# A change to a kernel

A Trainium2 kernel in Tile for eight cores. Each change is traced through the code before it is run; then its result is given, and at the end why.

## The inputs

The reference program's inputs, by name, type and shape, before any split over the cores:

~~~text
x: bfloat16 [1, 384, 384, 128]
L0_conv_norm_g: bfloat16 [128]
L0_conv_norm_b: bfloat16 [128]
L0_conv_Wl: bfloat16 [128, 128]
L0_conv_bl: bfloat16 [128]
L0_conv_Wlg: bfloat16 [128, 128]
L0_conv_blg: bfloat16 [128]
L0_conv_Wr: bfloat16 [128, 128]
L0_conv_br: bfloat16 [128]
L0_conv_Wrg: bfloat16 [128, 128]
L0_conv_brg: bfloat16 [128]
L0_conv_onorm_g: bfloat16 [128]
L0_conv_onorm_b: bfloat16 [128]
L0_conv_Wout: bfloat16 [128, 128]
L0_conv_bout: bfloat16 [128]
L0_conv_Wg: bfloat16 [128, 128]
L0_conv_bg: bfloat16 [128]
L1_conv_W_left: bfloat16 [128, 128]
L1_conv_b_left: bfloat16 [128]
L1_conv_W_right: bfloat16 [128, 128]
L1_conv_b_right: bfloat16 [128]
L1_conv_W_gate: bfloat16 [128, 128]
L1_conv_b_gate: bfloat16 [128]
L1_conv_W_eq: bfloat16 [128, 128]
L1_conv_b_eq: bfloat16 [128]
L1_conv_W_out: bfloat16 [128, 128]
L1_conv_b_out: bfloat16 [128]
L1_conv_ln_scale: bfloat16 [128]
L1_conv_ln_bias: bfloat16 [128]
~~~

## The kernel

This version passes the check below.

~~~python
import contextlib
from concourse import mybir
from concourse.kernels.custom_comms.operand import get_peer_info
from concourse.libnrt import PhysicalAddress, logical_to_physical_core_id
from concourse.masks import make_identity
BF = mybir.dt.bfloat16
F32 = mybir.dt.float32
I32 = mybir.dt.int32
ALU = mybir.AluOpType
ACT = mybir.ActivationFunctionType
GROUPS = [list(range(8))]
ENG = mybir.EngineType
ORDERED = {ENG.PE, ENG.Activation, ENG.DVE}
N = 384
C = 128
ROWS = 48
NB = 4
RB = 12
EPS = 1e-5
MAGIC = 0x5F3759DF
NZ = 6
def input_shard_spec():
    return {"x": (None, ("core_a", "core_b", "hbm"), None, None)}
def _pa(arm, rank):
    logical = arm.logical - arm.logical % 8 + rank
    return PhysicalAddress.from_phys(logical_to_physical_core_id(logical, arm.node_id_4), node_id=arm.node_id_4)
def _variance(E, pool, st, v, n, tag):
    d = pool.tile([128, n], F32, tag=tag + "d", name=tag + "d")
    m = pool.tile([128, n], F32, tag=tag + "m", name=tag + "m")
    E.tensor_tensor(d, st[:, :, 1], st[:, :, 4], ALU.subtract)
    E.scalar_tensor_tensor(m, st[:, :, 2], EPS * C, st[:, :, 5], ALU.add, ALU.add)
    E.scalar_tensor_tensor(d, d, 0.25, d, ALU.mult, ALU.mult)
    E.scalar_tensor_tensor(v, m, 1.0 / C, d, ALU.mult, ALU.add)
def _rsqrt(E, pool, v, rstd, n, tag):
    i = pool.tile([128, n], I32, tag=tag + "i", name=tag + "i")
    y = pool.tile([128, n], F32, tag=tag + "y", name=tag + "y")
    t = pool.tile([128, n], F32, tag=tag + "t", name=tag + "t")
    E.tensor_scalar(i, v.bitcast(I32), 1, None, ALU.logical_shift_right)
    E.tensor_scalar(y.bitcast(I32), i, -1, MAGIC, ALU.mult, ALU.add)
    for k in range(2):
        E.tensor_tensor(t, y, y, ALU.mult)
        E.scalar_tensor_tensor(t, t, -0.5, v, ALU.mult, ALU.mult)
        E.scalar_tensor_tensor(rstd if k else y, t, 1.5, y, ALU.add, ALU.mult)
def _moments(E, pool, st, nm, rstd, n, tag):
    v = pool.tile([128, n], F32, tag=tag + "v", name=tag + "v")
    E.tensor_tensor(nm, st[:, :, 1], st[:, :, 4], ALU.add)
    E.tensor_scalar(nm, nm, -0.5, None, ALU.mult)
    _variance(E, pool, st, v, n, tag)
    _rsqrt(E, pool, v, rstd, n, tag)
def kernel(tc, ins, outs):
    nc = tc.nc
    x, out = ins["x"], outs[0]
    V, S, G, T = nc.vector, nc.scalar, nc.gpsimd, nc.tensor
    NP = ROWS // 2
    with contextlib.ExitStack() as es, contextlib.ExitStack() as es_p1:
        const = es.enter_context(tc.sbuf_pool(name="const", bufs=1))
        big = es.enter_context(tc.sbuf_pool(name="big", bufs=1))
        lrp = es.enter_context(tc.sbuf_pool(name="lrp", bufs=1))
        LB = 8 * 48 * RB * 2
        L = [lrp.tile([128, 8, 3, 16, RB], BF, name=f"L{b}", offset=b * LB) for b in range(NB)]
        Rr = big.tile([128, 48, 3, 8, NB, 4], BF, name="Rr")
        sx = const.tile([128, ROWS], F32, name="sx")
        p1 = es_p1.enter_context(tc.sbuf_pool(name="p1", bufs=2, reuse_waits="tile"))
        X = [p1.tile([128, 4, 3, 128], BF, name=f"X{k}", bufs=1) for k in range(ROWS // 4)]
        def xrow(r):
            return X[r // 4][:, r % 4]
        def load_x(k):
            nc.sync.dma_start(out=X[k].rearrange("p r s c -> p r (s c)"),
                              in_=x[0, 4 * k:4 * k + 4].rearrange("r (p s) c -> p r (s c)", s=3))
        load_x(0)
        ident = const.tile([128, 128], BF, name="ident")
        make_identity(nc, ident)
        ones = const.tile([128, 1], BF, name="ones")
        V.memset(ones, 1.0)
        Wcat = const.tile([128, 512], BF, name="Wcat")
        Wout = const.tile([128, 128], BF, name="Wout")
        Wg = const.tile([128, 128], BF, name="Wg")
        Wle = const.tile([128, 128], BF, name="Wle")
        Wgate = const.tile([128, 128], BF, name="Wgate")
        WrF = const.tile([128, 128], F32, name="WrF")
        WoC = const.tile([128, 128], BF, name="WoC")
        CC = const.tile([128, 128], BF, name="CC")
        lnsb = const.tile([128, 2, 128], BF, name="lnsb")
        vec = const.tile([128, 16], F32, name="vec")
        bo, bgx, ble, bgt, b384, bout1 = (vec[:, k:k + 1] for k in range(6))
        warm = const.tile([128, 1], BF, name="warm")
        S.activation(warm, ones, ACT.Sigmoid)
        groups = [(0, 2), (2, 4), (4, 8), (8, 12), (12, 18), (18, 24), (24, 36), (36, 48)]
        gst = {}
        def group_of(r):
            return next(k for k, (a, e) in enumerate(groups) if a <= r < e)
        def stats_rows(rows):
            for r in rows:
                g = group_of(r)
                r0, r1 = groups[g]
                if g not in gst:
                    gst[g] = [p1.tile([128, 36] + k, F32, name=nme, bufs=3)
                              for nme, k in (("st", [6]), ("nm", []), ("rstd", []))]
                st, nm, rstd = gst[g]
                for s in range(3):
                    V.bn_stats(st[:, (r - r0) * 3 + s], xrow(r)[:, s])
                if r == r1 - 1:
                    nt = 3 * (r1 - r0)
                    _moments(V, p1, st[:, 0:nt], nm[:, 0:nt], rstd[:, 0:nt], nt, f"a{nt}_")
        stats_rows(range(0, 4))
        with tc.sbuf_pool(name="prep", bufs=1) as pp, tc.psum_pool(name="prepp", bufs=1) as pps:
            vrow = pp.tile([2, 128], BF, name="vrow")
            raw = pp.tile([128, 4, 128], BF, name="raw")
            brow = pp.tile([1, 4, 128], BF, name="brow")
            for k, nme in enumerate(("norm_g", "norm_b")):
                nc.scalar.dma_start(out=vrow[k:k + 1, :], in_=ins["L0_conv_" + nme][None, :])
            for k, nme in enumerate(("Wl", "Wr", "Wlg", "Wrg")):
                (nc.sync if k % 2 else nc.scalar).dma_start(out=raw[:, k], in_=ins["L0_conv_" + nme][:, :])
            for k, nme in enumerate(("bl", "br", "blg", "brg")):
                (nc.sync if k % 2 else nc.scalar).dma_start(out=brow[:, k], in_=ins["L0_conv_" + nme][None, :])
            vps = pps.tile([128, 2], BF, name="vps")
            T.transpose(vps, vrow, ident[0:2, 0:2])
            vc = pp.tile([128, 2], F32, name="vc")
            V.tensor_copy(vc, vps)
            A0 = pp.tile([128, 128], BF, name="A0")
            G.affine_select(out=A0, in_=ident, pattern=[[0, 128]], compare_op=ALU.is_gt,
                            fill=-1.0, base=127, channel_multiplier=-1)
            M = pp.tile([128, 128], BF, name="M")
            V.tensor_scalar(M, A0, vc[:, 0:1], None, ALU.mult)
            V.tensor_copy(M[:, 127:128], vc[:, 1:2])
            e127 = pp.tile([1, 128], BF, name="e127")
            V.memset(e127, 0.0)
            V.memset(e127[:, 127:128], 1.0)
            wps = pps.tile([128, 512], F32, name="wps")
            T.matmul(wps, M, raw.rearrange("c g h -> c (g h)"), start=True, stop=False)
            T.matmul(wps, e127, brow.rearrange("c g h -> c (g h)"), start=False, stop=True)
            V.tensor_copy(Wcat, wps)
        for k in range(1, ROWS // 4):
            load_x(k)
        with tc.psum_pool(name="ps1", bufs=2, reuse_waits="tile") as ps1:
            zbuf = [p1.tile([128, 6, 128], BF, name=f"z{k}", bufs=1) for k in range(NZ)]
            for zb in zbuf:
                G.memset(zb[:, :, 127:128], 1.0)
            last = {}
            def normalise(t):
                r = 2 * t
                g = group_of(r)
                st, nm, rstd = gst[g]
                z = zbuf[t % NZ]
                for k in range(6):
                    rr = r + k // 3
                    i = (rr - groups[g][0]) * 3 + k % 3
                    eng = V if t == 0 and k % 2 else G
                    inst = eng.tensor_scalar(z[:, k, 0:127], xrow(rr)[:, k % 3, 0:127],
                                             nm[:, i:i + 1], rstd[:, i:i + 1], ALU.add, ALU.mult)
                last[G] = inst
            zTs = {}
            def transpose(t):
                r = 2 * t
                z = zbuf[t % NZ]
                zfull = ps1.tile([128, 8, 128], BF, name="zps")
                zps = zfull[:, 0:6]
                sxp = zfull[:, 6:8].rearrange("p a b -> p (a b)").bitcast(F32)
                for k in range(6):
                    T.transpose(zps[:, k], z[:, k], ident)
                for k in range(6):
                    T.matmul(sxp[:, k // 3:k // 3 + 1], xrow(r + k // 3)[:, k % 3], ones,
                             start=(k % 3 == 0), stop=(k % 3 == 2))
                zTs[t] = p1.tile([128, 6, 128], BF, name="zT")
                S.copy(zTs[t], zps)
                S.copy(sx[:, r:r + 2], sxp[:, 0:2])
            def project(t, LRs):
                r = 2 * t
                zT = zTs[t]
                for q in range(2):
                    rr = r + q
                    pos = (rr % RB % 3) * 4 + rr % RB // 3
                    pr = ps1.tile([128, 3, 512], F32, name="pr")
                    for k in range(3):
                        T.matmul(pr[:, k], zT[:, 3 * q + k], Wcat, start=True, stop=True)
                    sg = p1.tile([128, 3, 256], BF, name="sg")
                    last[S] = S.activation(sg, pr[:, :, 256:512], ACT.Sigmoid)
                    last[V] = V.tensor_tensor(
                        LRs[:, :, :, :, :, pos].rearrange("p l d s h -> p s (l d) h"),
                        pr[:, :, 0:256].rearrange("p s (m h) -> p s m h", h=16),
                        sg.rearrange("p s (m h) -> p s m h", h=16), ALU.mult)
            def exchange(b, LRs):
                Rt = p1.tile([128, 8, 3, 16, RB], BF, name="Rt")
                with tc.collective(replica_groups=GROUPS, shared_outs=[Rt, L[b]], sems=2) as cc:
                    inc = [cc.remote_dma_broadcast_einops(
                        dst.rearrange("p e s h r -> p e (s h r)"),
                        LRs[:, k].rearrange("p e s h r -> p e (s h r)"),
                        remote_sem=cc.sems[k], rearrange="R p S f -> S p R f")
                        for k, dst in ((1, Rt), (0, L[b]))]
                    cc.wait_inc(cc.sems[1], inc[0], acquire=[Rt])
                    cc.wait_inc(cc.sems[0], inc[1], acquire=[L[b]])
                return Rt
            def reorder(b, Rt, late):
                for sp, E in enumerate((G, V, S)):
                    with tc.issue_after(last[E].ins) if late else contextlib.nullcontext():
                        (E.copy if E is S else E.tensor_copy)(
                            Rr[:, :, sp, :, b, :],
                            Rt[:, :, :, :, sp * 4:sp * 4 + 4].rearrange("p e s h u -> p (s h) e u"))
            LRs, Rts = {}, {}
            ahead = 4
            with tc.manual_schedule(engines=ORDERED):
                normalise(0)
                for t in range(-2, NP):
                    if t >= 0 and t % 6 == 0:
                        LRs[t // 6] = p1.tile([128, 2, 8, 3, 16, RB], BF, name="LRs")
                    upto = min(ROWS, ahead + (4 if t < 0 else 3))
                    stats_rows(range(ahead, upto))
                    ahead = upto
                    if t >= 0:
                        project(t, LRs[t // 6])
                    if 0 <= t + 1 < NP:
                        transpose(t + 1)
                    if 0 < t + 2 < NP:
                        normalise(t + 2)
                    if t >= 6 and t % 6 == 1:
                        Rts[t // 6 - 1] = exchange(t // 6 - 1, LRs[t // 6 - 1])
                    if t >= 6 and t % 6 == 5:
                        reorder(t // 6 - 1, Rts[t // 6 - 1], True)
                    if t == 9:
                        _late_weights(tc, nc, ps1, ins, ident, Wout, Wg, Wle, Wgate, WrF, WoC, CC, lnsb,
                                      bo, bgx, ble, bgt, b384, bout1)
            Rts[NB - 1] = exchange(NB - 1, LRs[NB - 1])
            reorder(NB - 1, Rts[NB - 1], False)
        es_p1.close()
        with tc.sbuf_pool(name="p2", bufs=2, reuse_waits="tile") as p2, \
                tc.psum_pool(name="ps2", bufs=1, reuse_waits="tile") as ps2:
            crs, css, stats, xrs, subs = {}, {}, {}, {}, {}
            P = [{} for _ in range(ROWS // 2)]
            def bank2():
                return ps2.tile([128, 2, 512], F32, name="mm", bufs=3)
            def einsum_group(b, i):
                if i == 0:
                    css[b] = p2.tile([128, 8, RB, 3, 16], BF, name="cs", bufs=1)
                sp, half = i // 2, i % 2
                ep = bank2()
                for hl in range(8):
                    h = half * 8 + hl
                    for s in range(3):
                        T.matmul(ep[:, hl // 4, hl % 4 * 96:hl % 4 * 96 + 96],
                                 Rr[:, s * 16 + h, sp].rearrange("p e b u -> p (e b u)"),
                                 L[b][:, :, s, h, :], start=(s == 0), stop=(s == 2))
                for c in range(2):
                    dst = css[b][:, :, :, sp, half * 8 + c * 4:half * 8 + c * 4 + 4].rearrange("p d r l -> p (d r) l")
                    src = ep[:, c, 0:384].rearrange("p (l f) -> p f l", l=4)
                    (V.tensor_copy if (b == 0 and c) else S.copy)(dst, src)
            def core_exchange(b):
                cs = css[b]
                cr = p2.tile([128, 8, RB, 3, 16], BF, name="cr", bufs=3)
                with tc.collective(replica_groups=GROUPS, shared_outs=[cr], sems=1) as cc:
                    inc = cc.remote_dma_broadcast_einops(
                        cr.rearrange("p d r s h -> p d (r s h)"),
                        cs.rearrange("p d r s h -> p d (r s h)"),
                        remote_sem=cc.sems[0], rearrange="R p S f -> S p R f")
                    cc.wait_inc(cc.sems[0], inc, acquire=[cr])
                crs[b] = cr
                stats[b] = (p2.tile([128, RB * 3, 6], F32, name="st2"),
                            p2.tile([128, RB * 3], F32, name="nm2"),
                            p2.tile([128, RB * 3], F32, name="rstd2"))
            def core_stats(b, sub):
                st, nm, rstd = stats[b]
                for t in range(sub * 12, sub * 12 + 12):
                    V.bn_stats(st[:, t], crs[b][:, :, t // 3, t % 3, :])
                w = slice(sub * 12, sub * 12 + 12)
                _moments(V, p2, st[:, w], nm[:, w], rstd[:, w], 12, "b")
            def where(t):
                k = t // 2
                return k // 3, k % 3, t % 2
            def load(k):
                b, sub = k // 3, k % 3
                xrs[k] = p2.tile([128, 4, 3, 128], BF, name="xr", bufs=3)
                i0 = RB * b + sub
                nc.sync.dma_start(out=xrs[k].rearrange("p r s c -> p r (s c)"),
                                  in_=x[0, i0:i0 + 10:3].rearrange("r (p s) c -> p r (s c)", s=3))
            def mm(W, rhs):
                ps = bank2()
                for q in range(2):
                    T.matmul(ps[:, q, 0:N], W, rhs[:, q], start=True, stop=True)
                return ps
            def stage_a(t):
                b, sub, rp = where(t)
                d = P[t]
                xps = ps2.tile([128, 2, 3, 128], BF, name="tp", bufs=2)
                for q in range(2):
                    for s in range(3):
                        T.transpose(xps[:, q, s], xrs[t // 2][:, rp * 2 + q, s], ident)
                d["xT"] = xT = p2.tile([128, 2, N], BF, name="xT", bufs=6)
                S.activation(xT, xps.rearrange("h q s p -> h q (s p)"), ACT.Identity, bias=bout1)
            def stage_g0(t):
                d = P[t]
                gp = mm(Wg, d["xT"])
                d["g"] = p2.tile([128, 2, N], BF, name="g_", bufs=5)
                S.activation(d["g"], gp[:, :, 0:N], ACT.Sigmoid, bias=bgx)
            def stage_n(t):
                b, sub, rp = where(t)
                st, nm, rstd = stats[b]
                P[t]["n"] = n_ = p2.tile([128, 2, 3, 128], BF, name="n_", bufs=3)
                for q in range(2):
                    pos = sub * 4 + rp * 2 + q
                    for s in range(3):
                        i = pos * 3 + s
                        G.tensor_scalar(n_[:, q, s].rearrange("p (e h) -> p e h", e=8), crs[b][:, :, pos, s, :],
                                        nm[:, i:i + 1], rstd[:, i:i + 1], ALU.add, ALU.mult)
            def stage_b(t):
                n_ = P[t]["n"]
                nps = ps2.tile([128, 2, 3, 128], BF, name="tp", bufs=2)
                for q in range(2):
                    for s in range(3):
                        T.transpose(nps[:, q, s], n_[:, q, s], ident)
                P[t]["nT"] = p2.tile([128, 2, N], BF, name="nT")
                S.copy(P[t]["nT"], nps.rearrange("h q s p -> h q (s p)"))
            def stage_c(t):
                d = P[t]
                zo = mm(Wout, d["nT"])
                d["sz"] = p2.tile([128, 2], F32, name="sz", bufs=3)
                d["zg"] = p2.tile([128, 2, N], BF, name="zg", bufs=7)
                for q in range(2):
                    V.scalar_tensor_tensor(d["zg"][:, q], zo[:, q, 0:N], bo, d["g"][:, q], ALU.add, ALU.mult,
                                           accum_out=d["sz"][:, q:q + 1])
                d["x1"] = p2.tile([128, 2, N], BF, name="x1", bufs=7)
                V.tensor_tensor(d["x1"], d["zg"], d["xT"], ALU.add)
            def stage_d(t):
                d = P[t]
                gt = mm(Wgate, d["x1"])
                gs = p2.tile([128, 2, N], BF, name="gs")
                S.activation(gs, gt[:, :, 0:N], ACT.Sigmoid, bias=bgt)
                le = mm(Wle, d["x1"])
                rsp = le[:, 1, N:N + 2]
                b, sub, rp = where(t)
                i0 = b * RB + sub + rp * 6
                T.matmul(rsp, WrF, sx[:, i0:i0 + 4:3], start=True, stop=False)
                T.matmul(rsp, WrF, d["sz"], start=False, stop=True)
                d["y"] = y = d["zg"]
                V.scalar_tensor_tensor(y, le[:, :, 0:N], ble, gs, ALU.add, ALU.mult)
                rs = p2.tile([128, 2], F32, name="rs")
                V.tensor_scalar(rs, rsp, b384, None, ALU.add)
                d["Wi"] = p2.tile([128, 2, 128], BF, name="Wi", bufs=5)
                for q in range(2):
                    V.tensor_scalar(d["Wi"][:, q], WoC, rs[:, q:q + 1], None, ALU.mult)
            def finals(t):
                d = P[t]
                fin = bank2()
                for q in range(2):
                    for s in range(3):
                        f = fin[:, q, s * 128:s * 128 + 128]
                        T.matmul(f, d["y"][:, q, s * 128:s * 128 + 128], d["Wi"][:, q], start=True, stop=False)
                        T.matmul(f, d["x1"][:, q, s * 128:s * 128 + 128], CC, start=False, stop=True)
                return fin
            def stage_e(t):
                k, rp = t // 2, t % 2
                if rp == 0:
                    subs[k] = (p2.tile([128, 6, 6], F32, name="st3"), p2.tile([128, 6], F32, name="sq"))
                st, sq = subs[k]
                fin = finals(t)
                for s in range(3):
                    V.bn_stats(st[:, rp * 3 + s], fin[:, 0, s * 128:s * 128 + 128])
                    junk = p2.tile([128, 128], BF, name="junk")
                    S.activation(junk, fin[:, 1, s * 128:s * 128 + 128], ACT.Square,
                                 accum_out=sq[:, rp * 3 + s:rp * 3 + s + 1])
            def stage_f(k):
                st, sq = subs[k]
                v = p2.tile([128, 2, 6], F32, name="v3")
                rs3 = p2.tile([128, 2, 6], F32, name="rs3")
                _variance(V, p2, st, v[:, 0], 6, "f")
                V.tensor_scalar(v[:, 1], sq, 1.0 / C, EPS, ALU.mult, ALU.add)
                _rsqrt(V, p2, v.rearrange("p a b -> p (a b)"), rs3.rearrange("p a b -> p (a b)"), 12, "f")
                subs[k] = (rs3, p2.tile([128, 12, 128], BF, name="o", bufs=3))
            def stage_g(t):
                rs3, o = subs[t // 2]
                rp = t % 2
                fin = finals(t)
                o = o[:, rp * 6:rp * 6 + 6]
                for q in range(2):
                    for s in range(3):
                        S.activation(o[:, q * 3 + s], fin[:, q, s * 128:s * 128 + 128], ACT.Copy,
                                     scale=rs3[:, q, rp * 3 + s:rp * 3 + s + 1])
                G.tensor_tensor(o, o, lnsb[:, 0:1].to_broadcast([128, 6, 128]), ALU.mult)
                G.tensor_tensor(o, o, lnsb[:, 1:2].to_broadcast([128, 6, 128]), ALU.add)
            def send(k):
                o = subs[k][1].rearrange("p (r s) c -> p r (s c)", s=3)
                b, sub = k // 3, k % 3
                if k % 2:
                    land = lrp.tile([128, 7, 4, N], BF, name=f"land{k}", offset=0)
                else:
                    land = p2.tile([128, 7, 4, N], BF, name="land", bufs=1)
                def rows(r):
                    i0 = ROWS * r + RB * b + sub
                    return out[0, i0:i0 + 10:3].rearrange("u (p s) c -> p u (s c)", s=3)
                with tc.collective(replica_groups=GROUPS, shared_outs=[land], sems=1, stream="land",
                                   alternate_barrier_sems=True) as cc:
                    for arm in tc.SwitchCoreId([mybir.EngineType.Pool, mybir.EngineType.SP], n=128):
                        me = arm.logical % 8
                        if me == 0:
                            cc.wait_entry_barrier(synchronizes=[land])
                            total = sum(bin(get_peer_info(_pa(arm, r), arm.pa).peer_dma_mask).count("1")
                                        for r in range(1, 8))
                            cc.wait_inc(cc.sems[0], total, acquire=[land])
                            nc.sync.dma_start(out=rows(0), in_=o)
                            for r in range(1, 8):
                                nc.sync.dma_start(out=rows(r), in_=land[:, r - 1])
                        else:
                            peer = get_peer_info(arm.pa, _pa(arm, 0))
                            cc.remote_dma(land[:, me - 1], o, remote_sem=cc.sems[0],
                                          pid=peer.peer_pid, routing_id=peer.peer_routing_id,
                                          dma_engine_mask=peer.peer_dma_mask)
            LEAD = 4
            load(0)
            load(1)
            load(2)
            with tc.manual_schedule(engines=ORDERED):
                for i in range(6):
                    einsum_group(0, i)
                core_exchange(0)
                stage_a(0)
                for t in range(LEAD):
                    stage_a(t + 1) if t + 1 < LEAD else None
                    stage_g0(t) if t + 1 < LEAD else None
                for i in range(6):
                    einsum_group(1, i)
                core_exchange(1)
                core_stats(0, 0)
                stage_n(0)
                core_stats(0, 1)
                for t in range(NP + 8):
                    if 7 <= t < NP + 7:
                        stage_g(t - 7)
                    if 4 <= t < NP + 4:
                        stage_e(t - 4)
                    if t >= 6 and t % 2 == 0 and t // 2 - 3 < 12:
                        stage_f(t // 2 - 3)
                    if 3 <= t < NP + 3:
                        stage_d(t - 3)
                    if 1 <= t < NP + 1:
                        stage_c(t - 1)
                    if t < NP:
                        stage_b(t)
                    if t + 1 < NP:
                        stage_n(t + 1)
                    if t + LEAD - 1 < NP:
                        stage_g0(t + LEAD - 1)
                    if t + LEAD < NP:
                        stage_a(t + LEAD)
                        if t % 2 == 1 and (t + LEAD) // 2 + 1 < 12:
                            load((t + LEAD) // 2 + 1)
                    if t < 6:
                        einsum_group(2 + t // 3, t % 3 * 2)
                        einsum_group(2 + t // 3, t % 3 * 2 + 1)
                    if t == 3:
                        core_exchange(2)
                    if t == 6:
                        core_exchange(3)
                    if t % 2 == 0 and t // 2 + 2 < 12:
                        core_stats((t // 2 + 2) // 3, (t // 2 + 2) % 3)
                    if t >= 9 and t % 2 == 1:
                        send((t - 9) // 2)
def _late_weights(tc, nc, pps, ins, ident, Wout, Wg, Wle, Wgate, WrF, WoC, CC, lnsb,
                  bo, bgx, ble, bgt, b384, bout1):
    V, T = nc.vector, nc.tensor
    with tc.sbuf_pool(name="prep2", bufs=1) as pp:
        cols = ("L0_conv_onorm_g", "L0_conv_onorm_b", "L0_conv_bout", "L0_conv_bg", "L1_conv_b_left",
                "L1_conv_b_right", "L1_conv_b_gate", "L1_conv_b_eq", "L1_conv_b_out")
        vrow = pp.tile([9, 128], BF, name="vrow2")
        for k, nme in enumerate(cols):
            nc.sync.dma_start(out=vrow[k:k + 1, :], in_=ins[nme][None, :])
        w5 = pp.tile([128, 7, 128], BF, name="w5")
        for k, nme in enumerate(("L0_conv_Wout", "L0_conv_Wg", "L1_conv_W_left", "L1_conv_W_eq",
                                 "L1_conv_W_gate", "L1_conv_W_out", "L1_conv_W_right")):
            nc.sync.dma_start(out=w5[:, k], in_=ins[nme][:, :])
        lnrow = pp.tile([1, 2, 128], BF, name="lnrow")
        nc.sync.dma_start(out=lnrow[:, 0], in_=ins["L1_conv_ln_scale"][None, :])
        nc.sync.dma_start(out=lnrow[:, 1], in_=ins["L1_conv_ln_bias"][None, :])
        psb = pps.tile([128, 8, 128], BF, name="zps").rearrange("p a b -> p (a b)")
        ps = psb.bitcast(F32)
        T.transpose(psb[:, 0:9], vrow, ident[0:9, 0:9])
        vb = pp.tile([128, 9], BF, name="vb")
        V.tensor_copy(vb, psb[:, 0:9])
        vc = pp.tile([128, 9], F32, name="vc2")
        V.tensor_copy(vc, vb)
        og, ob, bout0, bg0, bl1, br1, bgate1, beq1, bo1 = (vc[:, k:k + 1] for k in range(9))
        onesr = pp.tile([1, 128], BF, name="onesr")
        V.memset(onesr, 1.0)
        T.matmul(ps[:, 256:512], onesr, lnrow.rearrange("a b c -> a (b c)"), start=True, stop=True)
        V.tensor_copy(lnsb, ps[:, 256:512].rearrange("p (b c) -> p b c", b=2))
        V.tensor_scalar(Wout, w5[:, 0], og, None, ALU.mult)
        V.tensor_copy(Wg, w5[:, 1])
        V.tensor_tensor(Wle, w5[:, 2], w5[:, 3], ALU.add)
        V.tensor_copy(Wgate, w5[:, 4])
        V.tensor_copy(WrF, w5[:, 6])
        for k, (W, j) in enumerate(((w5[:, 0], 1), (Wg, 8), (Wle, 8), (Wgate, 8))):
            T.matmul(ps[:, 64 + k:65 + k], W, vb[:, j:j + 1], start=True, stop=True)
        V.tensor_tensor(bo, ps[:, 64:65], bout0, ALU.add)
        V.tensor_tensor(bgx, bg0, ps[:, 65:66], ALU.subtract)
        V.tensor_tensor(ble, bl1, beq1, ALU.add)
        V.tensor_tensor(ble, ble, ps[:, 66:67], ALU.subtract)
        V.tensor_tensor(bgt, bgate1, ps[:, 67:68], ALU.subtract)
        V.tensor_scalar(b384, br1, float(N), None, ALU.mult)
        V.tensor_copy(bout1, bo1)
        V.tensor_scalar(CC, ident, -1.0 / C, None, ALU.add)
        woT = pp.tile([128, 128], BF, name="woT")
        T.transpose(psb[:, 0:128], w5[:, 5], ident)
        V.tensor_copy(woT, psb[:, 0:128])
        T.matmul(ps[:, 128:256], woT, CC, start=True, stop=True)
        V.tensor_copy(WoC, ps[:, 128:256])
~~~

## The check

Each version is built for the chip and then run in the instruction-level simulator with its race detector on. The run must end, and the outputs must be finite and agree with the reference within bounds. A version can fail by a data race, a semaphore race, a deadlock, NaN or inf, wrong values, a read of memory that it has not written, or a refusal by the build. The simulator fills memory that was never written with NaN and refuses most reads of bytes that still belong to an earlier tile. Tile gives a tile its slot at its first write; tiles of one tag take their slots in the order in which the code first writes them, while other ready work may be reordered; a deadlock over slots is found when the kernel is built.

## Change 1, to the kernel above

~~~diff
--- before.py
+++ after.py
@@ -27,26 +27,42 @@
 def _variance(E, pool, st, v, n, tag):
     d = pool.tile([128, n], F32, tag=tag + "d", name=tag + "d")
     m = pool.tile([128, n], F32, tag=tag + "m", name=tag + "m")
-    E.tensor_tensor(d, st[:, :, 1], st[:, :, 4], ALU.subtract)
-    E.scalar_tensor_tensor(m, st[:, :, 2], EPS * C, st[:, :, 5], ALU.add, ALU.add)
-    E.scalar_tensor_tensor(d, d, 0.25, d, ALU.mult, ALU.mult)
-    E.scalar_tensor_tensor(v, m, 1.0 / C, d, ALU.mult, ALU.add)
+    return [
+        lambda: E.tensor_tensor(d, st[:, :, 1], st[:, :, 4], ALU.subtract),
+        lambda: E.scalar_tensor_tensor(m, st[:, :, 2], EPS * C, st[:, :, 5], ALU.add, ALU.add),
+        lambda: E.scalar_tensor_tensor(d, d, 0.25, d, ALU.mult, ALU.mult),
+        lambda: E.scalar_tensor_tensor(v, m, 1.0 / C, d, ALU.mult, ALU.add),
+    ]
 def _rsqrt(E, pool, v, rstd, n, tag):
     i = pool.tile([128, n], I32, tag=tag + "i", name=tag + "i")
     y = pool.tile([128, n], F32, tag=tag + "y", name=tag + "y")
     t = pool.tile([128, n], F32, tag=tag + "t", name=tag + "t")
-    E.tensor_scalar(i, v.bitcast(I32), 1, None, ALU.logical_shift_right)
-    E.tensor_scalar(y.bitcast(I32), i, -1, MAGIC, ALU.mult, ALU.add)
-    for k in range(2):
-        E.tensor_tensor(t, y, y, ALU.mult)
-        E.scalar_tensor_tensor(t, t, -0.5, v, ALU.mult, ALU.mult)
-        E.scalar_tensor_tensor(rstd if k else y, t, 1.5, y, ALU.add, ALU.mult)
+    def newton(out):
+        return [
+            lambda: E.tensor_tensor(t, y, y, ALU.mult),
+            lambda: E.scalar_tensor_tensor(t, t, -0.5, v, ALU.mult, ALU.mult),
+            lambda: E.scalar_tensor_tensor(out, t, 1.5, y, ALU.add, ALU.mult),
+        ]
+    return [
+        lambda: E.tensor_scalar(i, v.bitcast(I32), 1, None, ALU.logical_shift_right),
+        lambda: E.tensor_scalar(y.bitcast(I32), i, -1, MAGIC, ALU.mult, ALU.add),
+    ] + newton(y) + newton(rstd)
 def _moments(E, pool, st, nm, rstd, n, tag):
     v = pool.tile([128, n], F32, tag=tag + "v", name=tag + "v")
-    E.tensor_tensor(nm, st[:, :, 1], st[:, :, 4], ALU.add)
-    E.tensor_scalar(nm, nm, -0.5, None, ALU.mult)
-    _variance(E, pool, st, v, n, tag)
-    _rsqrt(E, pool, v, rstd, n, tag)
+    steps = _variance(E, pool, st, v, n, tag)
+    return steps[:1] + [lambda: E.tensor_tensor(nm, st[:, :, 1], st[:, :, 4], ALU.add)] + steps[1:] + [
+        lambda: E.tensor_scalar(nm, nm, -0.5, None, ALU.mult)] + _rsqrt(E, pool, v, rstd, n, tag)
+def _weave(main, chain):
+    main, chain = list(main), list(chain)
+    n, done = len(main), 0
+    for k, one in enumerate(main):
+        one()
+        upto = -(-len(chain) * (k + 1) // n)
+        for step in chain[done:upto]:
+            step()
+        done = upto
+    for step in chain[done:]:
+        step()
 def kernel(tc, ins, outs):
     nc = tc.nc
     x, out = ins["x"], outs[0]
@@ -85,24 +101,33 @@
         bo, bgx, ble, bgt, b384, bout1 = (vec[:, k:k + 1] for k in range(6))
         warm = const.tile([128, 1], BF, name="warm")
         S.activation(warm, ones, ACT.Sigmoid)
-        groups = [(0, 2), (2, 4), (4, 8), (8, 12), (12, 18), (18, 24), (24, 36), (36, 48)]
+        groups = [(0, 2), (2, 4), (4, 8)] + [(8, 12)] + [(a, a + 6) for a in range(12, ROWS, 6)]
         gst = {}
         def group_of(r):
             return next(k for k, (a, e) in enumerate(groups) if a <= r < e)
         def stats_rows(rows):
+            main, chain = [], []
             for r in rows:
                 g = group_of(r)
                 r0, r1 = groups[g]
                 if g not in gst:
-                    gst[g] = [p1.tile([128, 36] + k, F32, name=nme, bufs=3)
+                    gst[g] = [p1.tile([128, 18] + k, F32, name=nme, bufs=4)
                               for nme, k in (("st", [6]), ("nm", []), ("rstd", []))]
                 st, nm, rstd = gst[g]
                 for s in range(3):
-                    V.bn_stats(st[:, (r - r0) * 3 + s], xrow(r)[:, s])
+                    main.append(lambda o=st[:, (r - r0) * 3 + s], i=xrow(r)[:, s]: V.bn_stats(o, i))
                 if r == r1 - 1:
                     nt = 3 * (r1 - r0)
-                    _moments(V, p1, st[:, 0:nt], nm[:, 0:nt], rstd[:, 0:nt], nt, f"a{nt}_")
-        stats_rows(range(0, 4))
+                    chain += _moments(V, p1, st[:, 0:nt], nm[:, 0:nt], rstd[:, 0:nt], nt, f"a{nt}_")
+            return main, chain
+        for rows in (range(0, 2), range(2, 4)):
+            main, chain = stats_rows(rows)
+            if rows[0] == 0:
+                _weave(main, [])
+                first = chain
+            else:
+                _weave(main, first)
+                first = chain
         with tc.sbuf_pool(name="prep", bufs=1) as pp, tc.psum_pool(name="prepp", bufs=1) as pps:
             vrow = pp.tile([2, 128], BF, name="vrow")
             raw = pp.tile([128, 4, 128], BF, name="raw")
@@ -132,6 +157,7 @@
             V.tensor_copy(Wcat, wps)
         for k in range(1, ROWS // 4):
             load_x(k)
+        late = _late_loads(nc, p1, ins)
         with tc.psum_pool(name="ps1", bufs=2, reuse_waits="tile") as ps1:
             zbuf = [p1.tile([128, 6, 128], BF, name=f"z{k}", bufs=1) for k in range(NZ)]
             for zb in zbuf:
@@ -166,6 +192,9 @@
                 S.copy(sx[:, r:r + 2], sxp[:, 0:2])
             def project(t, LRs):
                 r = 2 * t
+                todo = []
+                def gated(o, a, g):
+                    last[V] = V.tensor_tensor(o, a, g, ALU.mult)
                 zT = zTs[t]
                 for q in range(2):
                     rr = r + q
@@ -175,10 +204,14 @@
                         T.matmul(pr[:, k], zT[:, 3 * q + k], Wcat, start=True, stop=True)
                     sg = p1.tile([128, 3, 256], BF, name="sg")
                     last[S] = S.activation(sg, pr[:, :, 256:512], ACT.Sigmoid)
-                    last[V] = V.tensor_tensor(
-                        LRs[:, :, :, :, :, pos].rearrange("p l d s h -> p s (l d) h"),
-                        pr[:, :, 0:256].rearrange("p s (m h) -> p s m h", h=16),
-                        sg.rearrange("p s (m h) -> p s m h", h=16), ALU.mult)
+                    lin = pr[:, :, 0:256]
+                    if q:
+                        lin = p1.tile([128, 3, 256], BF, name="lin")
+                        S.copy(lin, pr[:, :, 0:256])
+                    todo.append(lambda o=LRs[:, :, :, :, :, pos].rearrange("p l d s h -> p s (l d) h"),
+                                a=lin.rearrange("p s (m h) -> p s m h", h=16),
+                                g=sg.rearrange("p s (m h) -> p s m h", h=16): gated(o, a, g))
+                return todo
             def exchange(b, LRs):
                 Rt = p1.tile([128, 8, 3, 16, RB], BF, name="Rt")
                 with tc.collective(replica_groups=GROUPS, shared_outs=[Rt, L[b]], sems=2) as cc:
@@ -197,30 +230,31 @@
                             Rr[:, :, sp, :, b, :],
                             Rt[:, :, :, :, sp * 4:sp * 4 + 4].rearrange("p e s h u -> p (s h) e u"))
             LRs, Rts = {}, {}
-            ahead = 4
+            ahead, chain = 4, first
             with tc.manual_schedule(engines=ORDERED):
                 normalise(0)
                 for t in range(-2, NP):
                     if t >= 0 and t % 6 == 0:
                         LRs[t // 6] = p1.tile([128, 2, 8, 3, 16, RB], BF, name="LRs")
-                    upto = min(ROWS, ahead + (4 if t < 0 else 3))
-                    stats_rows(range(ahead, upto))
+                    upto = min(ROWS, ahead + (4 if t < 0 else 2))
+                    main, chain_next = stats_rows(range(ahead, upto))
                     ahead = upto
                     if t >= 0:
-                        project(t, LRs[t // 6])
+                        main += project(t, LRs[t // 6])
                     if 0 <= t + 1 < NP:
                         transpose(t + 1)
+                    _weave(main, chain)
+                    chain = chain_next
                     if 0 < t + 2 < NP:
                         normalise(t + 2)
                     if t >= 6 and t % 6 == 1:
                         Rts[t // 6 - 1] = exchange(t // 6 - 1, LRs[t // 6 - 1])
                     if t >= 6 and t % 6 == 5:
                         reorder(t // 6 - 1, Rts[t // 6 - 1], True)
-                    if t == 9:
-                        _late_weights(tc, nc, ps1, ins, ident, Wout, Wg, Wle, Wgate, WrF, WoC, CC, lnsb,
-                                      bo, bgx, ble, bgt, b384, bout1)
-            Rts[NB - 1] = exchange(NB - 1, LRs[NB - 1])
-            reorder(NB - 1, Rts[NB - 1], False)
+                Rts[NB - 1] = exchange(NB - 1, LRs[NB - 1])
+                _late_weights(nc, p1, ps1, late, ident, Wout, Wg, Wle, Wgate, WrF, WoC, CC, lnsb,
+                              bo, bgx, ble, bgt, b384, bout1)
+                reorder(NB - 1, Rts[NB - 1], False)
         es_p1.close()
         with tc.sbuf_pool(name="p2", bufs=2, reuse_waits="tile") as p2, \
                 tc.psum_pool(name="ps2", bufs=1, reuse_waits="tile") as ps2:
@@ -256,12 +290,14 @@
                 stats[b] = (p2.tile([128, RB * 3, 6], F32, name="st2"),
                             p2.tile([128, RB * 3], F32, name="nm2"),
                             p2.tile([128, RB * 3], F32, name="rstd2"))
-            def core_stats(b, sub):
+            dve, chains = [], []
+            def core_stats(b, lo, hi):
                 st, nm, rstd = stats[b]
-                for t in range(sub * 12, sub * 12 + 12):
-                    V.bn_stats(st[:, t], crs[b][:, :, t // 3, t % 3, :])
-                w = slice(sub * 12, sub * 12 + 12)
-                _moments(V, p2, st[:, w], nm[:, w], rstd[:, w], 12, "b")
+                main = [lambda t=t: V.bn_stats(st[:, t], crs[b][:, :, t // 3, t % 3, :]) for t in range(lo, hi)]
+                return main
+            def core_moments(b, lo, hi):
+                st, nm, rstd = stats[b]
+                return _moments(V, p2, st[:, lo:hi], nm[:, lo:hi], rstd[:, lo:hi], hi - lo, "b")
             def where(t):
                 k = t // 2
                 return k // 3, k % 3, t % 2
@@ -314,10 +350,11 @@
                 d["sz"] = p2.tile([128, 2], F32, name="sz", bufs=3)
                 d["zg"] = p2.tile([128, 2, N], BF, name="zg", bufs=7)
                 for q in range(2):
-                    V.scalar_tensor_tensor(d["zg"][:, q], zo[:, q, 0:N], bo, d["g"][:, q], ALU.add, ALU.mult,
-                                           accum_out=d["sz"][:, q:q + 1])
+                    dve.append(lambda q=q: V.scalar_tensor_tensor(
+                        d["zg"][:, q], zo[:, q, 0:N], bo, d["g"][:, q], ALU.add, ALU.mult,
+                        accum_out=d["sz"][:, q:q + 1]))
                 d["x1"] = p2.tile([128, 2, N], BF, name="x1", bufs=7)
-                V.tensor_tensor(d["x1"], d["zg"], d["xT"], ALU.add)
+                dve.append(lambda: V.tensor_tensor(d["x1"], d["zg"], d["xT"], ALU.add))
             def stage_d(t):
                 d = P[t]
                 gt = mm(Wgate, d["x1"])
@@ -330,12 +367,12 @@
                 T.matmul(rsp, WrF, sx[:, i0:i0 + 4:3], start=True, stop=False)
                 T.matmul(rsp, WrF, d["sz"], start=False, stop=True)
                 d["y"] = y = d["zg"]
-                V.scalar_tensor_tensor(y, le[:, :, 0:N], ble, gs, ALU.add, ALU.mult)
                 rs = p2.tile([128, 2], F32, name="rs")
-                V.tensor_scalar(rs, rsp, b384, None, ALU.add)
                 d["Wi"] = p2.tile([128, 2, 128], BF, name="Wi", bufs=5)
-                for q in range(2):
-                    V.tensor_scalar(d["Wi"][:, q], WoC, rs[:, q:q + 1], None, ALU.mult)
+                dve.append(lambda: V.tensor_scalar(rs, rsp, b384, None, ALU.add))
+                dve.append(lambda: V.scalar_tensor_tensor(y, le[:, :, 0:N], ble, gs, ALU.add, ALU.mult))
+                for q in range(2):
+                    dve.append(lambda q=q: V.tensor_scalar(d["Wi"][:, q], WoC, rs[:, q:q + 1], None, ALU.mult))
             def finals(t):
                 d = P[t]
                 fin = bank2()
@@ -351,19 +388,21 @@
                     subs[k] = (p2.tile([128, 6, 6], F32, name="st3"), p2.tile([128, 6], F32, name="sq"))
                 st, sq = subs[k]
                 fin = finals(t)
-                for s in range(3):
-                    V.bn_stats(st[:, rp * 3 + s], fin[:, 0, s * 128:s * 128 + 128])
-                    junk = p2.tile([128, 128], BF, name="junk")
-                    S.activation(junk, fin[:, 1, s * 128:s * 128 + 128], ACT.Square,
-                                 accum_out=sq[:, rp * 3 + s:rp * 3 + s + 1])
+                for i in range(6):
+                    f = fin[:, i // 3, i % 3 * 128:i % 3 * 128 + 128]
+                    if rp == 0:
+                        dve.append(lambda i=i, f=f: V.bn_stats(st[:, i], f))
+                    else:
+                        junk = p2.tile([128, 128], BF, name="junk")
+                        S.activation(junk, f, ACT.Square, accum_out=sq[:, i:i + 1])
             def stage_f(k):
                 st, sq = subs[k]
                 v = p2.tile([128, 2, 6], F32, name="v3")
-                rs3 = p2.tile([128, 2, 6], F32, name="rs3")
-                _variance(V, p2, st, v[:, 0], 6, "f")
-                V.tensor_scalar(v[:, 1], sq, 1.0 / C, EPS, ALU.mult, ALU.add)
-                _rsqrt(V, p2, v.rearrange("p a b -> p (a b)"), rs3.rearrange("p a b -> p (a b)"), 12, "f")
+                rs3 = p2.tile([128, 12], F32, name="rs3")
                 subs[k] = (rs3, p2.tile([128, 12, 128], BF, name="o", bufs=3))
+                chains.extend(_variance(V, p2, st, v[:, 0], 6, "f"))
+                chains.append(lambda: V.tensor_scalar(v[:, 1], sq, 1.0 / C, EPS, ALU.mult, ALU.add))
+                chains.extend(_rsqrt(V, p2, v.rearrange("p a b -> p (a b)"), rs3, 12, "f"))
             def stage_g(t):
                 rs3, o = subs[t // 2]
                 rp = t % 2
@@ -372,7 +411,7 @@
                 for q in range(2):
                     for s in range(3):
                         S.activation(o[:, q * 3 + s], fin[:, q, s * 128:s * 128 + 128], ACT.Copy,
-                                     scale=rs3[:, q, rp * 3 + s:rp * 3 + s + 1])
+                                     scale=rs3[:, rp * 6 + q * 3 + s:rp * 6 + q * 3 + s + 1])
                 G.tensor_tensor(o, o, lnsb[:, 0:1].to_broadcast([128, 6, 128]), ALU.mult)
                 G.tensor_tensor(o, o, lnsb[:, 1:2].to_broadcast([128, 6, 128]), ALU.add)
             def send(k):
@@ -417,86 +456,96 @@
                 for i in range(6):
                     einsum_group(1, i)
                 core_exchange(1)
-                core_stats(0, 0)
+                _weave(core_stats(0, 0, 12), [])
+                _weave(core_stats(0, 12, 36), core_moments(0, 0, 12))
+                _weave([], core_moments(0, 12, 36))
                 stage_n(0)
-                core_stats(0, 1)
                 for t in range(NP + 8):
+                    nb, i = t // 6 + 1, t % 6
+                    if nb < NB and i:
+                        lo, hi = ((0, 0), (0, 9), (9, 18), (18, 27), (27, 36), (36, 36))[i]
+                        dve.extend(core_stats(nb, lo, hi))
+                        if i == 5:
+                            chains.extend(core_moments(nb, 0, 36))
+                    if 1 <= t < NP + 1:
+                        stage_c(t - 1)
+                    if 3 <= t < NP + 3:
+                        stage_d(t - 3)
+                    if t < NP:
+                        stage_b(t)
+                    if t + LEAD - 1 < NP:
+                        stage_g0(t + LEAD - 1)
+                    if t + LEAD < NP:
+                        stage_a(t + LEAD)
+                        if t % 2 == 1 and (t + LEAD) // 2 + 1 < 12:
+                            load((t + LEAD) // 2 + 1)
                     if 7 <= t < NP + 7:
                         stage_g(t - 7)
                     if 4 <= t < NP + 4:
                         stage_e(t - 4)
                     if t >= 6 and t % 2 == 0 and t // 2 - 3 < 12:
                         stage_f(t // 2 - 3)
-                    if 3 <= t < NP + 3:
-                        stage_d(t - 3)
-                    if 1 <= t < NP + 1:
-                        stage_c(t - 1)
-                    if t < NP:
-                        stage_b(t)
-                    if t + 1 < NP:
-                        stage_n(t + 1)
-                    if t + LEAD - 1 < NP:
-                        stage_g0(t + LEAD - 1)
-                    if t + LEAD < NP:
-                        stage_a(t + LEAD)
-                        if t % 2 == 1 and (t + LEAD) // 2 + 1 < 12:
-                            load((t + LEAD) // 2 + 1)
                     if t < 6:
                         einsum_group(2 + t // 3, t % 3 * 2)
                         einsum_group(2 + t // 3, t % 3 * 2 + 1)
+                    _weave(dve, chains)
+                    dve.clear()
+                    chains.clear()
+                    if t + 1 < NP:
+                        stage_n(t + 1)
                     if t == 3:
                         core_exchange(2)
                     if t == 6:
                         core_exchange(3)
-                    if t % 2 == 0 and t // 2 + 2 < 12:
-                        core_stats((t // 2 + 2) // 3, (t // 2 + 2) % 3)
                     if t >= 9 and t % 2 == 1:
                         send((t - 9) // 2)
-def _late_weights(tc, nc, pps, ins, ident, Wout, Wg, Wle, Wgate, WrF, WoC, CC, lnsb,
+def _late_loads(nc, pp, ins):
+    cols = ("L0_conv_onorm_g", "L0_conv_onorm_b", "L0_conv_bout", "L0_conv_bg", "L1_conv_b_left",
+            "L1_conv_b_right", "L1_conv_b_gate", "L1_conv_b_eq", "L1_conv_b_out")
+    vrow = pp.tile([9, 128], BF, name="vrow2", bufs=1)
+    for k, nme in enumerate(cols):
+        nc.sync.dma_start(out=vrow[k:k + 1, :], in_=ins[nme][None, :])
+    w5 = pp.tile([128, 7, 128], BF, name="w5", bufs=1)
+    for k, nme in enumerate(("L0_conv_Wout", "L0_conv_Wg", "L1_conv_W_left", "L1_conv_W_eq",
+                             "L1_conv_W_gate", "L1_conv_W_out", "L1_conv_W_right")):
+        nc.sync.dma_start(out=w5[:, k], in_=ins[nme][:, :])
+    lnrow = pp.tile([1, 2, 128], BF, name="lnrow", bufs=1)
+    nc.sync.dma_start(out=lnrow[:, 0], in_=ins["L1_conv_ln_scale"][None, :])
+    nc.sync.dma_start(out=lnrow[:, 1], in_=ins["L1_conv_ln_bias"][None, :])
+    return vrow, w5, lnrow
+def _late_weights(nc, pp, pps, late, ident, Wout, Wg, Wle, Wgate, WrF, WoC, CC, lnsb,
                   bo, bgx, ble, bgt, b384, bout1):
     V, T = nc.vector, nc.tensor
-    with tc.sbuf_pool(name="prep2", bufs=1) as pp:
-        cols = ("L0_conv_onorm_g", "L0_conv_onorm_b", "L0_conv_bout", "L0_conv_bg", "L1_conv_b_left",
-                "L1_conv_b_right", "L1_conv_b_gate", "L1_conv_b_eq", "L1_conv_b_out")
-        vrow = pp.tile([9, 128], BF, name="vrow2")
-        for k, nme in enumerate(cols):
-            nc.sync.dma_start(out=vrow[k:k + 1, :], in_=ins[nme][None, :])
-        w5 = pp.tile([128, 7, 128], BF, name="w5")
-        for k, nme in enumerate(("L0_conv_Wout", "L0_conv_Wg", "L1_conv_W_left", "L1_conv_W_eq",
-                                 "L1_conv_W_gate", "L1_conv_W_out", "L1_conv_W_right")):
-            nc.sync.dma_start(out=w5[:, k], in_=ins[nme][:, :])
-        lnrow = pp.tile([1, 2, 128], BF, name="lnrow")
-        nc.sync.dma_start(out=lnrow[:, 0], in_=ins["L1_conv_ln_scale"][None, :])
-        nc.sync.dma_start(out=lnrow[:, 1], in_=ins["L1_conv_ln_bias"][None, :])
-        psb = pps.tile([128, 8, 128], BF, name="zps").rearrange("p a b -> p (a b)")
-        ps = psb.bitcast(F32)
-        T.transpose(psb[:, 0:9], vrow, ident[0:9, 0:9])
-        vb = pp.tile([128, 9], BF, name="vb")
-        V.tensor_copy(vb, psb[:, 0:9])
-        vc = pp.tile([128, 9], F32, name="vc2")
-        V.tensor_copy(vc, vb)
-        og, ob, bout0, bg0, bl1, br1, bgate1, beq1, bo1 = (vc[:, k:k + 1] for k in range(9))
-        onesr = pp.tile([1, 128], BF, name="onesr")
-        V.memset(onesr, 1.0)
-        T.matmul(ps[:, 256:512], onesr, lnrow.rearrange("a b c -> a (b c)"), start=True, stop=True)
-        V.tensor_copy(lnsb, ps[:, 256:512].rearrange("p (b c) -> p b c", b=2))
-        V.tensor_scalar(Wout, w5[:, 0], og, None, ALU.mult)
-        V.tensor_copy(Wg, w5[:, 1])
-        V.tensor_tensor(Wle, w5[:, 2], w5[:, 3], ALU.add)
-        V.tensor_copy(Wgate, w5[:, 4])
-        V.tensor_copy(WrF, w5[:, 6])
-        for k, (W, j) in enumerate(((w5[:, 0], 1), (Wg, 8), (Wle, 8), (Wgate, 8))):
-            T.matmul(ps[:, 64 + k:65 + k], W, vb[:, j:j + 1], start=True, stop=True)
-        V.tensor_tensor(bo, ps[:, 64:65], bout0, ALU.add)
-        V.tensor_tensor(bgx, bg0, ps[:, 65:66], ALU.subtract)
-        V.tensor_tensor(ble, bl1, beq1, ALU.add)
-        V.tensor_tensor(ble, ble, ps[:, 66:67], ALU.subtract)
-        V.tensor_tensor(bgt, bgate1, ps[:, 67:68], ALU.subtract)
-        V.tensor_scalar(b384, br1, float(N), None, ALU.mult)
-        V.tensor_copy(bout1, bo1)
-        V.tensor_scalar(CC, ident, -1.0 / C, None, ALU.add)
-        woT = pp.tile([128, 128], BF, name="woT")
-        T.transpose(psb[:, 0:128], w5[:, 5], ident)
-        V.tensor_copy(woT, psb[:, 0:128])
-        T.matmul(ps[:, 128:256], woT, CC, start=True, stop=True)
-        V.tensor_copy(WoC, ps[:, 128:256])
+    vrow, w5, lnrow = late
+    psb = pps.tile([128, 8, 128], BF, name="zps").rearrange("p a b -> p (a b)")
+    ps = psb.bitcast(F32)
+    T.transpose(psb[:, 0:9], vrow, ident[0:9, 0:9])
+    vb = pp.tile([128, 9], BF, name="vb")
+    V.tensor_copy(vb, psb[:, 0:9])
+    vc = pp.tile([128, 9], F32, name="vc2")
+    V.tensor_copy(vc, vb)
+    og, ob, bout0, bg0, bl1, br1, bgate1, beq1, bo1 = (vc[:, k:k + 1] for k in range(9))
+    onesr = pp.tile([1, 128], BF, name="onesr")
+    V.memset(onesr, 1.0)
+    T.matmul(ps[:, 256:512], onesr, lnrow.rearrange("a b c -> a (b c)"), start=True, stop=True)
+    V.tensor_copy(lnsb, ps[:, 256:512].rearrange("p (b c) -> p b c", b=2))
+    V.tensor_scalar(Wout, w5[:, 0], og, None, ALU.mult)
+    V.tensor_copy(Wg, w5[:, 1])
+    V.tensor_tensor(Wle, w5[:, 2], w5[:, 3], ALU.add)
+    V.tensor_copy(Wgate, w5[:, 4])
+    V.tensor_copy(WrF, w5[:, 6])
+    for k, (W, j) in enumerate(((w5[:, 0], 1), (Wg, 8), (Wle, 8), (Wgate, 8))):
+        T.matmul(ps[:, 64 + k:65 + k], W, vb[:, j:j + 1], start=True, stop=True)
+    V.tensor_tensor(bo, ps[:, 64:65], bout0, ALU.add)
+    V.tensor_tensor(bgx, bg0, ps[:, 65:66], ALU.subtract)
+    V.tensor_tensor(ble, bl1, beq1, ALU.add)
+    V.tensor_tensor(ble, ble, ps[:, 66:67], ALU.subtract)
+    V.tensor_tensor(bgt, bgate1, ps[:, 67:68], ALU.subtract)
+    V.tensor_scalar(b384, br1, float(N), None, ALU.mult)
+    V.tensor_copy(bout1, bo1)
+    V.tensor_scalar(CC, ident, -1.0 / C, None, ALU.add)
+    woT = pp.tile([128, 128], BF, name="woT")
+    T.transpose(psb[:, 0:128], w5[:, 5], ident)
+    V.tensor_copy(woT, psb[:, 0:128])
+    T.matmul(ps[:, 128:256], woT, CC, start=True, stop=True)
+    V.tensor_copy(WoC, ps[:, 128:256])
~~~

### Trace

1. The hunks in order.
   - `_variance`, `_rsqrt` and `_moments` return lists of lambdas, and `_weave` emits a main list with a chain spread through it.
   - Phase 1 groups become 2, 2, 4, 4, then 6 rows each. Tags `st`/`nm`/`rstd` become 18 wide with `bufs=4`. `stats_rows` returns its work.
   - `_late_loads` runs early in `p1`, and `_late_weights` moves after the loop.
   - `project` defers its multiply and adds the tag `lin` for q=1.
   - `ahead` steps by 2, and each chain is emitted one trip late.
   - Phase 2: `dve`/`chains` lists, block-wide `core_moments`, `stage_e` splits by `rp`, `rs3` is flat, and the stages are reordered.

2. Do the lambdas bind late to the wrong value? `newton(out)` binds `out` per call. Loop variables go in as defaults: `lambda t=t`, `q=q`, `i=i, f=f`, `o=..., a=..., g=...`. The names `d`, `zo`, `le`, `gs`, `rs` and `y` are locals of one stage call. In `stage_f`, `st, sq` are taken before `subs[k]` is replaced. Each lambda sees its own tiles.

3. `_weave` with an empty main: n=0, the loop does not run, and the tail emits the whole chain, as `_weave([], core_moments(0, 12, 36))` needs. With main 12 and chain 14, `upto` ends at 14. No step is lost or doubled.

4. Is every phase 1 statistic written before `normalise`? The group (0,2) chain is woven with rows 2 to 3, before `normalise(0)`. The (2,4) chain is emitted at t=-2; `normalise(1)` comes at t=-1. Rows 4 to 8 are read at t=-2 with their chain at t=-1; `normalise(2)` is at t=0. Rows 12 to 18 end at t=2, chain at t=3, `normalise(6)` at t=4. The last group, 42 to 48, ends at t=17, chain at t=18, `normalise(21)` at t=19. Always one trip ahead.

5. `bufs=4` on `st`: group 6 (rows 24 to 30) first writes at t=6 over group 2's slot, last read by its chain at t=-1. Widths of 18 fit the largest group, 3*6. Closed.

6. `project`: PSUM `pr` is 3 banks times 2 slots, plus `zps` 2 banks, 8 in all. The deferred multiply of q=0 reads `pr`; q=1 reads `lin`, which `S.copy` fills before it. Can PE block on DVE in a circle? At t+1 a `pr` can wait for the DVE multiply of t, which needs matmuls and Sigmoids of t. `sg` and `lin` (two slots each) wait likewise on the earlier weave. `last[V]` is set when the lambda runs, before any `reorder` uses it. `exchange` at t%6==1 reads an `LRs` completed at the previous t%6==5 weave. Nothing circular.

7. `_late_weights` now runs inside the ordered region after t=23. Outside `_late_weights`, its outputs (`bout1`, `Wg`, `WoC`) are first read in phase 2. `vrow2`, `w5` and `lnrow` are loaded by DMA under those names first. Its `zps` tile follows the last transposes. `Rt` for block 3 reuses block 1's slot, whose `reorder` was at t=17. Fine.

8. Phase 2, producer against reader across the deferred weave. `stage_d(t-3)` reads `x1` and `sz` emitted in the weave of t-2. `stage_e(t-4)` reads `y` and `Wi` from the weave of t-1. `stage_f(0)` at t=6 reads `st` (weave of t=4) and `sq` (t=5). `stage_g(0)` at t=7 reads `rs3` from the weave at t=6. `send(0)` at t=9 follows `stage_g(1)` at t=8.

9. Layout of the last statistic: `rp==0` puts six `bn_stats` in `st`, `rp==1` six Square sums in `sq`. `v[:, 0]` and `v[:, 1]` flatten to 0..5 and 6..11, and the scale index is `rp * 6 + q * 3 + s`. Squares without a mean suit rows already centred by `CC`. The indices agree.

10. PSUM `mm`, three slots: a steady trip writes zo, gt, le, gp, fin(g), fin(e). Does gp deadlock on zo, whose DVE reader is emitted later? In DVE order zo's readers come before anything needing fin(e), behind only earlier-trip work, `core_stats` and steps of `chains`. fin(g) and fin(e) wait at most for ACT reading gt, its first job of the trip, and for DVE reading zo and le, which the already issued matmuls feed. The next le waits for fin(e)'s reader, in the earlier weave. At t<6 the two einsum tiles wait on gp and fin(g), read by ACT. No cycle.

11. SBUF ring depths: `zg(t-1)` and `x1(t-1)` are written in the weave of t over t-8, last used by `stage_g(t-8)` at t-1. `Wi(t-3)` reuses `Wi(t-8)`, likewise done. `sz(t-1)` reuses `sz(t-4)`, read at t-1. `xT(t+4)` replaces `xT(t-2)` and `g_` replaces g(t-2), both read in the weave of t-1. All close.

12. `cs` has `bufs=1`: einsum(3,0) at t=3 needs `core_exchange(2)`, emitted later in that trip. ACT waits for Pool; Pool's `stage_n(4)` needs only `cr[0]`, pre-loop moments and the slot of `n_(1)`, read by PE at t=1. The exchange needs the copies of t=0..2. No return edge.

13. Block statistics: block 1 gets 9 `bn_stats` at t=1..4 and its chain at t=5, woven before `stage_n(6)`. `core_exchange(2)` at t=3 precedes its stats at t=7; block 3's exchange at t=6 precedes t=13. `st2` for block 2 reuses block 0's slot, last used at t=4.

14. Tag "b" now holds widths 12, 24 and 36; Tile sizes a slot to the largest. Phase 2 bytes at 32-byte padding: cs, cr, xr, xT, g_, n_, nT, zg, x1, gs, Wi, o, land total 128512; small tiles 6016, of which "b" is 6*2*160=1920; L and Rr 73728; const 4160. The sum is 212416. The Trainium skill leaves 224-16 KiB, about 208 KiB. It fits by about 400. Phase 1 sums to about 197 KB.

15. Weighing: no unwritten read, cycle or index fault was found. The riskiest new access is PE's gp write, should it take zo's slot, before zo's deferred reader is emitted; `_weave(dve, chains)` puts that reader ahead of all DVE work depending on later matmuls. The remaining doubt is the narrow SBUF margin. The forecast is a pass.

Verdict before the run: it passes the check (chance of passing: 77 in 100).

### Result

The version passed the check.

## Why change 1 passed

A near version read memory that it had not written, or went out of bounds:

~~~text
concourse.bass_interp.WorkerFailure: Worker process crashed during simulation: 1 (exit code 1), 2 (exit code 1), 3 (exit code 1), 4 (exit code 1), 5 (exit code 1), 6 (exit code 1), 7 (exit code 1), 8 (exit code 1)
Worker 1 raised RuntimeError: Attempt to read data for sbuf tensor st_296 (id: 71) accessed memory that's partially uninitialized
(The other workers' errors are in this exception's `raised`, and on stderr.)
~~~

From that version to this one:

~~~diff
--- before.py
+++ after.py
@@ -128,5 +128,5 @@
             else:
                 _weave(main, first)
-                _weave([], chain)
+                first = chain
         with tc.sbuf_pool(name="prep", bufs=1) as pp, tc.psum_pool(name="prepp", bufs=1) as pps:
             vrow = pp.tile([2, 128], BF, name="vrow")
@@ -231,5 +231,5 @@
                             Rt[:, :, :, :, sp * 4:sp * 4 + 4].rearrange("p e s h u -> p (s h) e u"))
             LRs, Rts = {}, {}
-            ahead, chain = 4, []
+            ahead, chain = 4, first
             with tc.manual_schedule(engines=ORDERED):
                 normalise(0)
@@ -244,6 +244,4 @@
                     if 0 <= t + 1 < NP:
                         transpose(t + 1)
-                    if t == -2:
-                        chain, chain_next = chain_next, []
                     _weave(main, chain)
                     chain = chain_next
~~~

Each moments chain opens with `E.tensor_tensor(d, st[:, :, 1], st[:, :, 4], ALU.subtract)`, which reads every column of its group. It must therefore not be woven with the `bn_stats` that fill that group. `_weave` keeps the order inside each of its two lists, but it spreads the chain through the main list by count alone and looks at no dependence between them. In the loop, `_weave(main, chain)` followed by `chain = chain_next` holds each new chain for one trip. At t=-2, `ahead, chain = 4, first` supplies the chain of rows 2 to 4, whose statistics are already emitted.

The near version added `if t == -2:` with `chain, chain_next = chain_next, []`, so the chain of rows 4 to 8 joined its own 12 `bn_stats`. With 14 steps over 12, `upto` is ceil(14/12) = 2 after the first `bn_stats`. The subtract, and then the add into `nm`, read 12 columns when one was written. The message reports a partially uninitialized `st_296`. No other chain of the near version is woven with the `bn_stats` of its own group, so this is the `st` tile of rows 4 to 8. In the passing version this chain runs at t=-1, and `normalise(2)` reads its result at t=0.

The deciding rule comes from the code (a chain needs every column of its group) and from the message (the simulator refuses unwritten memory).

On a chip. No chip run of this version is shown, and a pass in the simulator leaves that open.

The trace in hindsight. Step 4 decided it by placing each group's `bn_stats` and chain in separate trips.

Step 4, "Always one trip ahead": rows 8 to 12 have their chain at t=0 and `normalise(4)` at t=2, two trips.

Step 10, "the two einsum tiles wait on gp and fin(g), read by ACT": `stage_g` starts at t=7. At t=3 the six tiles are zo, gt, le, gp and two einsum tiles, which can take the slots of gt (ACT) and le (DVE). The le reader needs no einsum, so no cycle follows.

Step 10, "The next le waits for fin(e)'s reader, in the earlier weave": this holds only on even trips. On odd trips `stage_e` has `rp == 1`, and ACT's Square reads fin(e) outside any weave. That reader still belongs to the earlier trip, so no cycle follows.

Step 13, "last used at t=4": block 0's `st2` is last read by the moments chain before the loop. It is `nm2` and `rstd2` that `stage_n(5)` reads at t=4. The reuse is safe either way.

Step 14, "small tiles 6016": with `sz` (3*32) they are 6112, so the sum is 212512 and the margin about 300.

The result settles the build, space and deadlock doubts.

To carry over. When a dependent chain is woven into a list of producers, check that the chain reads only what an earlier weave finished, especially on the first trip, where the delayed chain is seeded by hand.
